# Edge attention: each off-diagonal block of the symmetric score matrix is computed once, stored in DRAM, and transposed for the mirrored block

A Trainium2 kernel in raw Bass, reviewed for correctness before it was run.

## The reference

~~~python
import numpy as np
import jax
import jax.numpy as jnp
def _softmax(x, axis=-1):
    return jax.nn.softmax(x, axis=axis)
def _gelu(x):
    return jax.nn.gelu(x, approximate=True)
def _silu(x):
    return jax.nn.silu(x)
def _sigmoid(x):
    return jax.nn.sigmoid(x)
def _layernorm(x, axis=-1, eps=1e-5):
    m = jnp.mean(x, axis=axis, keepdims=True)
    v = jnp.var(x, axis=axis, keepdims=True)
    return (x - m) / jnp.sqrt(v + eps)
def _scatter_add(tgt, idx, src, axis=0):
    return tgt.at[idx].add(src)
def _segment_sum(src, seg, n):
    return jax.ops.segment_sum(src, seg, n)
kernel_name = 'mk_adj_resnorm_d4_adj_512_c9a5fb'
def setup_inputs(seed: int = 0):
    np.random.seed(seed)
    _w = jnp.asarray
    def _rec_inputs():
        import jax
        import jax.numpy as jnp
        _gk = jax.random.key(seed)
        x = -0.0005207 + 1.001 * jax.random.normal(jax.random.fold_in(_gk, 1), (2708, 512), jnp.float32)
        _a = jax.random.bernoulli(jax.random.fold_in(_gk, 2), 0.00295421, (2708, 2708))
        _a = jnp.logical_or(_a, jnp.swapaxes(_a, -1, -2))
        _a = jnp.logical_or(_a, jnp.eye(2708, dtype=bool))
        _af = _a.astype(jnp.float32)
        adj = _af
        return x, adj
    x, adj = _rec_inputs()
    def _L0_gnn_setup():
        import jax, jax.numpy as jnp
        import numpy as np
        N = 4096
        INPUT_DIM = 512
        KEY_DIM = 64
        OUT_DIM = 512
        N_HEADS = 8
        def _xavier_normal(key, shape, gain):
            fan_in, fan_out = (shape[-2], shape[-1])
            std = gain * (2.0 / (fan_in + fan_out)) ** 0.5
            return jax.random.normal(key, shape, dtype=jnp.float32) * std
        key = jax.random.key(seed)
        kx, ka, kk, kq, kv, ko = jax.random.split(key, 6)
        gain = 2.0 ** 0.5
        node_matrix = jax.random.normal(kx, (N, INPUT_DIM), dtype=jnp.float32)
        adjacency_matrix = jax.random.randint(ka, (N, N), 0, 2).astype(jnp.float32)
        Wks = _xavier_normal(kk, (N_HEADS, INPUT_DIM, KEY_DIM), gain)
        Wqs = _xavier_normal(kq, (N_HEADS, INPUT_DIM, KEY_DIM), gain)
        Wvs = _xavier_normal(kv, (N_HEADS, INPUT_DIM, KEY_DIM), gain)
        Wo = _xavier_normal(ko, (N_HEADS, KEY_DIM, OUT_DIM), gain)
        return {'node_matrix': node_matrix, 'adjacency_matrix': adjacency_matrix, 'Wks': Wks, 'Wqs': Wqs, 'Wvs': Wvs, 'Wo': Wo}
    _L0_gnn_all = _L0_gnn_setup()
    _L0_gnn_in = {k: v for k, v in _L0_gnn_all.items() if k in ('Wks', 'Wqs', 'Wvs', 'Wo', )}
    del _L0_gnn_all
    def _L1_gnn_setup():
        import jax, jax.numpy as jnp
        import numpy as np
        N_NODES = 8192
        DIM = 512
        key = jax.random.key(seed)
        k1, k2, k3, k4 = jax.random.split(key, 4)
        x = jax.random.normal(k1, (N_NODES, DIM), dtype=jnp.float32)
        adj = jax.random.uniform(k2, (N_NODES, N_NODES), dtype=jnp.float32)
        bound = 1.0 / np.sqrt(DIM)
        W = jax.random.uniform(k3, (DIM, DIM), minval=-bound, maxval=bound, dtype=jnp.float32)
        b = jax.random.uniform(k4, (DIM,), minval=-bound, maxval=bound, dtype=jnp.float32)
        return {'x': x, 'adj': adj, 'W': W, 'b': b}
    _L1_gnn_all = _L1_gnn_setup()
    _L1_gnn_in = {k: v for k, v in _L1_gnn_all.items() if k in ('W', 'b', )}
    del _L1_gnn_all
    def _L2_gnn_setup():
        import jax, jax.numpy as jnp
        import numpy as np
        N = 8192
        D_IN = 512
        D_OUT = 512
        NEG_BIG = -9000000000000000.0
        key = jax.random.key(seed)
        kx, ka, kw, kb, kn, ke = jax.random.split(key, 6)
        x = jax.random.normal(kx, (N, D_IN), dtype=jnp.float32)
        adj = (jax.random.uniform(ka, (N, N)) > 0.9).astype(jnp.float32)
        stdv = 1.0 / np.sqrt(D_OUT)
        weight = jax.random.uniform(kw, (D_IN, D_OUT), minval=-stdv, maxval=stdv, dtype=jnp.float32)
        bias = jax.random.uniform(kb, (D_OUT,), minval=-stdv, maxval=stdv, dtype=jnp.float32)
        node_w = jax.random.uniform(kn, (D_IN, 1), minval=-1.0, maxval=1.0, dtype=jnp.float32)
        stdv_e = 1.0 / np.sqrt(D_IN)
        edge_w = jax.random.uniform(ke, (D_IN, D_IN), minval=-stdv_e, maxval=stdv_e, dtype=jnp.float32)
        return {'x': x, 'adj': adj, 'weight': weight, 'bias': bias, 'node_w': node_w, 'edge_w': edge_w}
    _L2_gnn_all = _L2_gnn_setup()
    _L2_gnn_in = {k: v for k, v in _L2_gnn_all.items() if k in ('weight', 'bias', 'node_w', 'edge_w', )}
    del _L2_gnn_all
    def _L3_gnn_setup():
        import jax, jax.numpy as jnp
        import numpy as np
        N = 8192
        D_IN = 512
        D_OUT = 512
        key = jax.random.key(seed)
        k1, k2, k3, k4 = jax.random.split(key, 4)
        x = jax.random.normal(k1, (N, D_IN), dtype=jnp.float32)
        adj = jax.random.uniform(k2, (N, N), dtype=jnp.float32)
        bound = 1.0 / np.sqrt(D_IN)
        W = jax.random.uniform(k3, (D_OUT, D_IN), minval=-bound, maxval=bound, dtype=jnp.float32)
        b = jax.random.uniform(k4, (D_OUT,), minval=-bound, maxval=bound, dtype=jnp.float32)
        return {'x': x, 'adj': adj, 'W': W, 'b': b}
    _L3_gnn_all = _L3_gnn_setup()
    _L3_gnn_in = {k: v for k, v in _L3_gnn_all.items() if k in ('W', 'b', )}
    del _L3_gnn_all
    return {
        "x": x,
        "adj": adj,
        "L0_gnn_Wks": _L0_gnn_in["Wks"],
        "L0_gnn_Wqs": _L0_gnn_in["Wqs"],
        "L0_gnn_Wvs": _L0_gnn_in["Wvs"],
        "L0_gnn_Wo": _L0_gnn_in["Wo"],
        "L1_gnn_W": _L1_gnn_in["W"],
        "L1_gnn_b": _L1_gnn_in["b"],
        "L2_gnn_weight": _L2_gnn_in["weight"],
        "L2_gnn_bias": _L2_gnn_in["bias"],
        "L2_gnn_node_w": _L2_gnn_in["node_w"],
        "L2_gnn_edge_w": _L2_gnn_in["edge_w"],
        "L3_gnn_W": _L3_gnn_in["W"],
        "L3_gnn_b": _L3_gnn_in["b"],
    }
def reference(x, adj, L0_gnn_Wks, L0_gnn_Wqs, L0_gnn_Wvs, L0_gnn_Wo, L1_gnn_W, L1_gnn_b, L2_gnn_weight, L2_gnn_bias, L2_gnn_node_w, L2_gnn_edge_w, L3_gnn_W, L3_gnn_b):
    import jax
    import jax.numpy as jnp
    def _L0_gnn_ref(node_matrix, adjacency_matrix, Wks, Wqs, Wvs, Wo):
        import jax, jax.numpy as jnp
        import numpy as np
        N = 4096
        INPUT_DIM = 512
        KEY_DIM = 64
        OUT_DIM = 512
        N_HEADS = 8
        def _xavier_normal(key, shape, gain):
            fan_in, fan_out = (shape[-2], shape[-1])
            std = gain * (2.0 / (fan_in + fan_out)) ** 0.5
            return jax.random.normal(key, shape, dtype=jnp.float32) * std
        n = adjacency_matrix.shape[0]
        adj = jnp.maximum(adjacency_matrix, jnp.eye(n, dtype=adjacency_matrix.dtype))
        keys = jnp.einsum('nj,hjk->hnk', node_matrix, Wks)
        queries = jnp.einsum('nj,hjk->hnk', node_matrix, Wqs)
        values = jnp.einsum('nj,hjk->hnk', node_matrix, Wvs)
        key_dim = Wks.shape[-1]
        atts = jnp.einsum('hqk,hmk->hqm', queries, keys) / key_dim ** 0.5
        atts = atts - 1e+16 * (1.0 - adj)[None, :, :]
        atts = jax.nn.softmax(atts, axis=-1)
        return jnp.einsum('hqm,hmk,hko->qo', atts, values, Wo)
    def _L1_gnn_ref(x, adj, W, b):
        import jax, jax.numpy as jnp
        import numpy as np
        N_NODES = 8192
        DIM = 512
        agg = jnp.matmul(adj, x)
        out = jnp.matmul(agg, W.T) + b
        return jax.nn.relu(out)
    def _L2_gnn_ref(x, adj, weight, bias, node_w, edge_w):
        import jax, jax.numpy as jnp
        import numpy as np
        N = 8192
        D_IN = 512
        D_OUT = 512
        NEG_BIG = -9000000000000000.0
        node_att = jax.nn.softmax(x @ node_w, axis=0)
        h = x @ edge_w
        e = h @ h.T
        e = jnp.where(adj > 0, e, NEG_BIG)
        edge_att = jax.nn.softmax(e, axis=1)
        combined_att = node_att * edge_att
        support = x @ weight
        output = adj * combined_att @ support
        return output + bias
    def _L3_gnn_ref(x, adj, W, b):
        import jax, jax.numpy as jnp
        import numpy as np
        N = 8192
        D_IN = 512
        D_OUT = 512
        a = adj + jnp.eye(adj.shape[0], dtype=adj.dtype)
        d = jnp.sum(a, axis=1) ** (-0.5)
        a_norm = d[:, None] * a * d[None, :]
        support = a_norm @ x
        out = support @ W.T + b
        out = jax.nn.relu(out)
        return out
    x = _layernorm(x + _L0_gnn_ref(x, adj, L0_gnn_Wks, L0_gnn_Wqs, L0_gnn_Wvs, L0_gnn_Wo), axis=-1)
    x = _layernorm(x + _L1_gnn_ref(x, adj, L1_gnn_W, L1_gnn_b), axis=-1)
    x = _layernorm(x + _L2_gnn_ref(x, adj, L2_gnn_weight, L2_gnn_bias, L2_gnn_node_w, L2_gnn_edge_w), axis=-1)
    x = _layernorm(x + _L3_gnn_ref(x, adj, L3_gnn_W, L3_gnn_b), axis=-1)
    return x
_drawn_inputs = setup_inputs
def setup_inputs(seed=0):
    import zlib
    import numpy as np
    out = dict(_drawn_inputs(seed))
    spreads = {}
    factors = {'L1_gnn_b': 5.702, 'L2_gnn_weight': 8.0, 'L2_gnn_node_w': 7.538, 'L3_gnn_b': 3.54}
    for name, (base, spread) in spreads.items():
        noise = np.random.default_rng([zlib.crc32(name.encode()), seed]).standard_normal(out[name].shape)
        drawn = base * np.exp(spread * noise) if base else spread * noise
        out[name] = jnp.asarray(drawn.astype(out[name].dtype))
    for name, factor in factors.items():
        out[name] = (out[name] * factor).astype(out[name].dtype)
    return out
~~~

## The kernel before

This version passed the check below.

Parts that the change does not touch are left out, as marked.

~~~python
from contextlib import ExitStack
import numpy as np
import concourse.bass as bass
from concourse import mybir
F32 = mybir.dt.float32
F16 = mybir.dt.float16
ALU = mybir.AluOpType
ACT = mybir.ActivationFunctionType
AX = mybir.AxisListType
P = 128
N = 2708
D = 512
H = 8
KD = 64
T = -(-N // P)
NP = T * P
LAST = N - (T - 1) * P
J = D // P
BANK = 512
CHUNK = 2 * BANK
CHUNKS = [(c, min(CHUNK, N - c)) for c in range(0, N, CHUNK)]
NC = len(CHUNKS)
GB = BANK // P
GROUPS = [list(range(g, min(g + GB, T))) for g in range(0, T, GB)]
NG = len(GROUPS)
assert NG == 2 * NC and T % 2 == 0 and N % P
X_S, W_S, Q_S, V_S, P_S, O_S = 16.0, 256.0, 16.0, 16.0, 1024.0, 16.0
XW = 1.0 / (X_S * W_S)
EPS = 1e-5
BIG0 = 1e16
BIG2 = -9000000000000000.0
def wait_apart(eng, sem, value, met):
    if not isinstance(value, int):
        value = eng.to_reg(value)
    eng.wait_ge(met, 1)
    eng.wait_ge(sem, value)
def rows_of(k):
    return P if k < T - 1 else LAST
class Scope:
    def __init__(self, nc, ctx, tag):
        self.nc, self.ctx, self.tag, self.sems = nc, ctx, tag, []
# ... lines 42 to 46 left out
    def sb(self, name, shape, dt=F32):
        return self.ctx.enter_context(self.nc.sbuf_tensor(f"{self.tag}_{name}", shape, dt))
    def ps(self, name, shape):
        return self.ctx.enter_context(self.nc.psum_tensor(f"{self.tag}_{name}", shape, F32))
    def sem(self, name):
        self.sems.append(self.nc.alloc_semaphore(f"{self.tag}_{name}"))
# ... lines 53 to 59 left out
class Weights:
# ... lines 61 to 74 left out
    def split_high(self, nc, act):
        for (_s, stage, high, _l), loaded in zip(self.parts, self.loaded):
            act.wait_ge(loaded, 16)
            nc.scalar.activation(high, stage, ACT.Copy, scale=W_S).then_inc(self.high_ready, 1)
    def split_low(self, nc, dve):
        for n, (_s, stage, high, low) in enumerate(self.parts):
# ... lines 81 to 83 left out
    def wait(self, pe, n):
        pe.wait_ge(self.low_ready, 2 * n + 2)
def pairs(eng, begin, end, step):
    turns = (end - begin) // 2
    with eng.Fori(0, turns) as i:
# ... lines 89 to 92 left out
def after(m, u):
    return (m, 1) if u == 0 else (m + 1, 0)
def project(nc, tag, x_rows, ident, weights, jobs, score=None, degrees=None, xt_rows=None, later=(),
            prefetch=()):
    with ExitStack() as ctx:
# ... lines 98 to 134 left out
        def _(sp):
# ... lines 136 to 142 left out
            def keep(m, u):
                if xt_rows is not None:
                    sp.wait_ge(xt_low, 2 * m + u + 1)
                    sp.dma_start(xt_rows[bass.ds((2 * m + u) * P, P), :],
                                 xt[:, u, :, :, :].rearrange("p a j r -> p (a j r)")) \
                        .then_inc(xt_stored[u], 16)
            def late(m, u):
                load(m, u)
                keep(*before(*before(m, u)))
# ... lines 152 to 168 left out
        def _(pe):
            def turn(m, u):
# ... lines 171 to 173 left out
                for j in range(J):
                    mm = nc.tensor.transpose(ps_t[:, u, j * P:(j + 1) * P],
                                             x_in[:, u, j * P:(j + 1) * P], ident[:, :])
                mm.then_inc(turned, 1)
            def multiply(m, u):
                pe.wait_ge(xt_low, 2 * m + u + 1)
                for n, (kind, wh, wl, _) in enumerate(jobs):
# ... lines 181 to 188 left out
                    else:
                        for c in range(J):
                            mm = product3(nc, ps_job[n][:, u, c * P:(c + 1) * P],
                                          lambda a, j: w[a][:, j, c * P:(c + 1) * P],
                                          lambda b, j: xt[:, u, b, j, :])
                    mm.then_inc(made, 1)
            def step(m, u):
                turn(*after(m, u))
# ... lines 197 to 203 left out
        def _(act):
            def split(m, u):
# ... lines 206 to 210 left out
                nc.scalar.activation(xt[:, u, 0, :, :], ps_t[:, u, :].rearrange("p (j r) -> p j r", j=J),
                                     ACT.Copy, scale=X_S).then_inc(xt_high, 1)
            def finish(m, u):
                t = 2 * m + u
# ... lines 215 to 233 left out
        def _(dve):
# ... lines 235 to 278 left out
            finish(T // 2 - 1, 1)
def before(m, u):
    return (m, 0) if u == 1 else (m - 1, 1)
def is_tile(m, u, t):
    return isinstance(m, int) and 2 * m + u == t
class Norm:
# ... lines 285 to 321 left out
    def store(self, sp, rows, m, u):
        sp.wait_ge(self.x_ready, 2 * m + u + 1)
        sp.dma_start(rows[bass.ds((2 * m + u) * P, P), :], self.out[:, u, :]).then_inc(self.stored[u], 16)
    def all_stored(self, sp):
        for u in range(2):
            sp.wait_ge(self.stored[u], 16 * (T // 2))
def attention(nc, x_rows, out_rows, xt_rows, adj_rows, kk, vv, wq, wo, ident):
    with ExitStack() as ctx:
# ... lines 330 to 371 left out
        EXTRA = {3: "ot", 4: "wo", 6: "q"}
        PER_TILE = NC * H
# ... lines 374 to 386 left out
        def highs(use, m, u):
            return 1 if is_tile(m, u, -1) else 2 * (2 * m + u) + {"ot": 1, "q": 2}[use] \
                - (1 if is_tile(m, u, T) else 0)
        def all_steps(eng, step, extra):
            def tile(m, u):
                first = is_tile(m, u, 0)
# ... lines 393 to 406 left out
        def _(sp):
# ... lines 408 to 416 left out
            load_xt(0)
            sp.dma_start(adj[:, 0, 0:N], adj_rows[0:P, :]).then_inc(adj_loaded[0], 16)
            spread(-1, 1)
            def tile(m, u):
                t = 2 * m + u
                last = is_tile(m, u, T - 1)
                if not is_tile(m, u, 0):
                    sp.wait_ge(slot_free, PER_TILE * t)
                if not last:
                    m1, u1 = after(m, u)
                    sp.dma_start(adj[:, u1, 0:N], adj_rows[bass.ds((t + 1) * P, P), :]) \
                        .then_inc(adj_loaded[u1], 16)
                    sp.wait_ge(misc_full, misc_of("q", *before(m, u)) + 1)
                    load_xt(t + 1)
                if not (isinstance(m, int) and m == 0):
                    sp.wait_ge(norm.mv_ready, t - 1)
                sp.dma_start(xres[:, u, :], x_rows[bass.ds(t * P, P), :]).then_inc(xres_loaded[u], 16)
                if not last:
                    spread(m, u)
# ... lines 436 to 444 left out
        def _(pool):
            nc.gpsimd.memset(adj[:, :, N:NP], 0.0).then_inc(pad_clear, 1)
            nc.gpsimd.memset(vv[:, :, :, P:P + 1], 1.0).then_inc(ones_ready, 1)
            norm.exponent(nc, pool)
            def bias(m, u):
                wait_apart(pool, diag_ready, 2 * m + u + 1, pad_clear)
                big = BIG0 * Q_S * Q_S
                nc.gpsimd.tensor_scalar(out=adj[:, u, 0:N], in0=adj[:, u, 0:N], scalar1=big, scalar2=-big,
                                        op0=ALU.mult, op1=ALU.add).then_inc(bias_ready, 1)
            def step(m, u, h, scores, _exp, _probs, tail):
                if tail and h == 2:
                    t, ou = 2 * m + u, 1 - u
# ... lines 457 to 473 left out
        def _(pe):
            def values(i, h, g):
# ... lines 476 to 484 left out
                return mm
            def step(m, u, h, scores, _exp, probs, tail):
                t = 2 * m + u
                i = t * H + h
                for c, (lo, width) in enumerate(CHUNKS):
                    if probs:
                        pe.wait_ge(exp_done, NC * (i - 2) + c + 1)
                        for g in (2 * c, 2 * c + 1):
# ... lines 493 to 495 left out
                            for k in GROUPS[g]:
                                r = rows_of(k)
                                mm = nc.tensor.transpose(ps_t[0:r, g % 2, (k % GB) * P:(k % GB + 1) * P],
                                                         sp_sb[:, h % 2, k * P:k * P + r], ident[:, :])
                            mm.then_inc(turned, 1)
                    if scores:
                        n, slot = PER_TILE * t + NC * h + c, (NC * h + c) % 2
                        if c == 0 and h == 0:
                            pe.wait_ge(q_spread, 64 * (t + 1))
                        if not (isinstance(n, int) and n < 2):
                            pe.wait_ge(slot_free, n - 1)
                        for a in range(2):
                            for z in range(0, width, BANK):
                                w = min(BANK, width - z)
                                mm = nc.tensor.matmul(slots[:, slot, z:z + w], q[:, u, h % 2, a, h // 2, :],
                                                      kk[:, h, lo + z:lo + z + w],
                                                      start=a == 0, stop=a == 1)
                        mm.then_inc(slot_full, 1)
                    if c == 0:
                        if tail:
# ... lines 516 to 522 left out
            def extra(use, m, u):
# ... lines 524 to 533 left out
                else:
                    pe.wait_ge(xt_loaded, 16 * (t + 2))
                    for c in range(J):
                        mm = product3(nc, ps_misc[:, c * P:(c + 1) * P],
                                      lambda a, j: wq[a][:, j, c * P:(c + 1) * P],
                                      lambda b, j: xt[:, b, j, :])
                mm.then_inc(misc_full, 1)
            pe.wait_ge(ones_ready, 1)
            all_steps(pe, step, extra)
        part_of = {"ot": (ot, O_S / V_S), "q": (q_raw, Q_S / 8.0 * XW)}
        @block.scalar
        def _(act):
# ... lines 546 to 567 left out
            def extra(use, m, u):
# ... lines 569 to 574 left out
                nc.scalar.activation(dst[:, 0, :, :], ps_misc[:, :].rearrange("p (j r) -> p j r", j=J),
                                     ACT.Copy, scale=scale).then_inc(misc_high, 1)
            all_steps(act, step, extra)
        @block.vector
        def _(dve):
            def step(m, u, h, scores, _exp, probs, tail):
                t = 2 * m + u
                i = t * H + h
                for c, (lo, width) in enumerate(CHUNKS):
# ... lines 584 to 590 left out
                    if scores:
                        if h == 0 and c == 0:
                            dve.wait_ge(bias_ready, t + 1)
                        wait_apart(dve, slot_full, PER_TILE * t + NC * h + c + 1, pad_clear)
                        nc.vector.tensor_tensor_reduce(
                            out=sp_sb[:, h % 2, lo:lo + width], in0=slots[:, (NC * h + c) % 2, 0:width],
                            in1=adj[:, u, lo:lo + width], scale=1.0 / (Q_S * Q_S), scalar=-3.0e38,
                            op0=ALU.add, op1=ALU.max, accum_out=mx[:, h % 2, c:c + 1]).then_inc(slot_free, 1)
                if scores:
                    dve.wait_ge(slot_free, PER_TILE * t + NC * (h + 1))
                    nc.vector.tensor_reduce(out=nmax[:, h % 2:h % 2 + 1], in_=mx[:, h % 2, :], axis=AX.X,
                                            op=ALU.max, negate=True).then_inc(nmax_ready, 1)
                    if h == 1 and not is_tile(m, u, T - 1):
                        diagonal(*after(m, u))
# ... lines 605 to 613 left out
            def extra(use, m, u):
                if use == "wo":
                    m1, u1 = before(m, u)
                    dve.wait_ge(misc_full, misc_of(use, m, u) + 1)
                    dve.wait_ge(xres_loaded[u1], 16 * m1 + 16)
                    norm.free(dve, m1, u1)
                    nc.vector.scalar_tensor_tensor(out=norm.r[:, :], in0=ps_misc[:, :], scalar=1.0 / (O_S * W_S),
                                                   in1=xres[:, u1, :], op0=ALU.mult, op1=ALU.add) \
                        .then_inc(misc_free, 1)
                    dve.wait_ge(misc_free, misc_of(use, m, u) + 1)
                    norm.statistics(nc, dve, 2 * m + u - 1)
                    return
                dve.wait_ge(misc_high, highs(use, m, u))
                dst, scale = part_of[use]
                nc.vector.scalar_tensor_tensor(
                    out=dst[:, 1, :, :], in0=ps_misc[:, :].rearrange("p (j r) -> p j r", j=J), scalar=scale,
                    in1=dst[:, 0, :, :], op0=ALU.mult, op1=ALU.subtract).then_inc(misc_free, 1)
            dve.wait_ge(pad_clear, 1)
            diagonal(0, 0)
            all_steps(dve, step, extra)
def edge_attention(nc, x_rows, out_rows, adj_rows, adj, ht, sup, z, bias_row, degree, ident):
    with ExitStack() as ctx:
        s = Scope(nc, ctx, "edge")
        bias = s.sb("bias", [P, N])
        junk = s.sb("junk", [P, N], F16)
        xres = s.sb("xres", [P, 2, D])
        sc = s.sb("scores", [P, 2, N])
        pt = [s.sb(f"pt_{a}", [P, 2, BANK], F16) for a in ("high", "low")]
        xb = s.sb("xb", [P, 2, D])
        mx, nmax = s.sb("mx", [P, NC]), s.sb("nmax", [P, 1])
        esum, ssum, rinv = s.sb("esum", [P, 2, NC]), s.sb("ssum", [P, 1]), s.sb("rinv", [P, 1])
        rscale = s.sb("rscale", [P, 2])
        z_max, z_all_max, z_neg_max = (s.sb(n, [P, 1]) for n in ("z_max", "z_all_max", "z_neg_max"))
        z_sum, z_all_sum, z_rinv = (s.sb(n, [P, 1]) for n in ("z_sum", "z_all_sum", "z_rinv"))
        z_exp, natt = s.sb("z_exp", [P, T]), s.sb("natt", [P, T])
        norm = Norm(s)
        slots = s.ps("slots", [P, 2, CHUNK])
        ps_t = s.ps("ps_t", [P, 2, BANK])
        ps_o = s.ps("ps_o", [P, 2, BANK])
        adj_loaded = [s.sem(f"adj_loaded{u}") for u in range(2)]
        xres_loaded = [s.sem(f"xres_loaded{u}") for u in range(2)]
        bias_ready = s.sem("bias_ready")
        slot_full = s.sem("slot_full")
        slot_free = s.sem("slot_free")
        nmax_ready = s.sem("nmax_ready")
        exp_done = s.sem("exp_done")
        weighed = s.sem("weighed")
        degree_ready = s.sem("degree_ready")
        ssum_ready = s.sem("ssum_ready")
        rinv_ready = s.sem("rinv_ready")
        rscale_ready = s.sem("rscale_ready")
        turned = s.sem("turned")
        pt_high = s.sem("pt_high")
        pt_low = s.sem("pt_low")
        used = s.sem("used")
        xb_ready = s.sem("xb_ready")
        r_ready = s.sem("r_ready")
        z_max_ready = s.sem("z_max_ready")
        z_all_max_ready = s.sem("z_all_max_ready")
        z_neg_max_ready = s.sem("z_neg_max_ready")
        z_exp_ready = s.sem("z_exp_ready")
        z_all_sum_ready = s.sem("z_all_sum_ready")
        z_rinv_ready = s.sem("z_rinv_ready")
        natt_ready = s.sem("natt_ready")
        block = ctx.enter_context(nc.Block())
        def tiles(eng, first, both, last):
            first(0, 0)
            both(0, 1)
            both(1, 0)
            pairs(eng, 3, T - 1, both)
            both(T // 2 - 1, 1)
            last(T // 2 - 1, 1)
        @block.sync
        def _(sp):
            def load(m, u):
                t = 2 * m + u
                if not (isinstance(m, int) and m == 0):
                    sp.wait_ge(weighed, NC * (t - 1))
                    sp.wait_ge(degree_ready, t - 1)
                    sp.dma_start(adj[:, u, :], adj_rows[bass.ds(t * P, P), :]).then_inc(adj_loaded[u], 16)
                    sp.wait_ge(xb_ready, t - 1)
                sp.dma_start(xres[:, u, :], x_rows[bass.ds(t * P, P), :]).then_inc(xres_loaded[u], 16)
            def late(m, u):
                load(m, u)
                if not is_tile(m, u, 2):
                    norm.store(sp, out_rows, *before(*before(*before(m, u))))
            load(0, 0)
            load(0, 1)
            late(1, 0)
            pairs(sp, 3, T - 1, late)
            late(T // 2 - 1, 1)
            for t in range(T - 3, T):
                norm.store(sp, out_rows, t // 2, t % 2)
            norm.all_stored(sp)
        @block.gpsimd
        def _(pool):
            norm.exponent(nc, pool)
            def prepare(m, u):
                t = 2 * m + u
                if not is_tile(m, u, 0):
                    wait_apart(pool, slot_free, NC * t, norm.power_ready)
                if not (isinstance(m, int) and m == 0):
                    wait_apart(pool, adj_loaded[u], 16 * m, norm.power_ready)
                nc.gpsimd.tensor_scalar(out=bias[:, :], in0=adj[:, u, :], scalar1=0.0, scalar2=BIG2 * Q_S * Q_S,
                                        op0=ALU.is_le, op1=ALU.mult).then_inc(bias_ready, 1)
                if not (isinstance(m, int) and m == 0):
                    pool.wait_ge(r_ready, t - 1)
                pool.wait_ge(xres_loaded[u], 16 * m + 16)
                nc.gpsimd.tensor_tensor(out=xb[:, u, :], in0=xres[:, u, :], in1=bias_row[:, :], op=ALU.add) \
                    .then_inc(xb_ready, 1)
            def both(m, u):
                prepare(m, u)
                norm.finish(nc, pool, *before(*before(m, u)))
            prepare(0, 0)
            pool.wait_ge(z_max_ready, 1)
            nc.gpsimd.partition_all_reduce(z_all_max[:, :], z_max[:, :], P, bass.bass_isa.ReduceOp.max) \
                .then_inc(z_all_max_ready, 1)
            prepare(0, 1)
            pool.wait_ge(z_exp_ready, 1)
            nc.gpsimd.partition_all_reduce(z_all_sum[:, :], z_sum[:, :], P, bass.bass_isa.ReduceOp.add) \
                .then_inc(z_all_sum_ready, 1)
            both(1, 0)
            both(1, 1)
            pairs(pool, 4, T, both)
            norm.finish(nc, pool, T // 2 - 1, 0)
            norm.finish(nc, pool, T // 2 - 1, 1)
        @block.tensor
        def _(pe):
            def scores(m, u, c):
                t, (lo, width) = 2 * m + u, CHUNKS[c]
                n, slot = NC * t + c, (NC * u + c) % 2
                if not (isinstance(n, int) and n < 2):
                    pe.wait_ge(slot_free, n - 1)
                banks = [(z, min(BANK, width - z)) for z in range(0, width, BANK)]
                terms = [(a, b, j) for j in range(J) for a, b in ((0, 0), (0, 1), (1, 0))]
                for k, (a, b, j) in enumerate(terms):
                    for z, w in banks:
                        mm = nc.tensor.matmul(slots[:, slot, z:z + w], ht[a][:, j, bass.ds(t * P, P)],
                                              ht[b][:, j, lo + z:lo + z + w],
                                              start=k == 0, stop=k == len(terms) - 1)
                mm.then_inc(slot_full, 1)
            def turn(m, u, g):
                t = 2 * m + u
                n = NG * t + g
                if g % 2 == 0:
                    pe.wait_ge(weighed, NC * t + g // 2 + 1)
                if not (isinstance(n, int) and n < 2):
                    pe.wait_ge(pt_low, n - 1)
                for k in GROUPS[g]:
                    r = rows_of(k)
                    mm = nc.tensor.transpose(ps_t[0:r, g % 2, (k % GB) * P:(k % GB + 1) * P],
                                             sc[:, u, k * P:k * P + r], ident[:, :])
                mm.then_inc(turned, 1)
            def multiply(m, u, g):
                t = 2 * m + u
# ... lines 769 to 771 left out
                for k in GROUPS[g]:
                    r = rows_of(k)
                    for a, b in ((0, 0), (0, 1), (1, 0)):
                        mm = nc.tensor.matmul(
                            ps_o[:, u, :], pt[a][0:r, g % 2, (k % GB) * P:(k % GB + 1) * P],
                            sup[b][0:r, k, :], start=k == 0 and a + b == 0,
                            stop=k == T - 1 and a == 1)
                mm.then_inc(used, 1)
            def products(m, u):
                for g in range(NG):
                    multiply(m, u, g)
                    if g + 2 < NG:
                        turn(m, u, g + 2)
            def first(m, u):
                for c in range(NC):
                    scores(m, u, c)
            def both(m, u):
                for c in range(NC - 1):
                    scores(m, u, c)
                turn(*before(m, u), 0)
                turn(*before(m, u), 1)
                scores(m, u, NC - 1)
                products(*before(m, u))
            def last(m, u):
                turn(m, u, 0)
                turn(m, u, 1)
                products(m, u)
            tiles(pe, first, both, last)
        @block.scalar
        def _(act):
            def exp(m, u, c):
                t, (lo, width) = 2 * m + u, CHUNKS[c]
                if c == 0:
                    act.wait_ge(nmax_ready, t + 1)
                    if not (isinstance(m, int) and m == 0):
                        act.wait_ge(ssum_ready, t - 1)
                nc.scalar.activation(sc[:, u, lo:lo + width], sc[:, u, lo:lo + width], ACT.Exp,
                                     bias=nmax[:, :], accum_out=esum[:, u, c:c + 1]).then_inc(exp_done, 1)
            def high(m, u, g):
                n = NG * (2 * m + u) + g
                act.wait_ge(turned, n + 1)
                if not (isinstance(n, int) and n < 2):
                    act.wait_ge(used, n - 1)
                w = P * len(GROUPS[g])
                nc.scalar.activation(pt[0][:, g % 2, 0:w], ps_t[:, g % 2, 0:w], ACT.Copy, scale=P_S) \
                    .then_inc(pt_high, 1)
            def sum_degree(m, u):
                t = 2 * m + u
                if not (isinstance(m, int) and m == 0):
                    act.wait_ge(adj_loaded[u], 16 * m)
                if not is_tile(m, u, 0):
                    act.wait_ge(degree_ready, t)
                nc.scalar.activation(junk[:, :], adj[:, u, :], ACT.Copy, accum_out=degree[:, bass.ds(t, 1)]) \
                    .then_inc(degree_ready, 1)
            def first(m, u):
                for c in range(NC):
                    exp(m, u, c)
                act.wait_ge(z_all_max_ready, 1)
                nc.scalar.mul(z_neg_max[:, :], z_all_max[:, :], -1.0).then_inc(z_neg_max_ready, 1)
                act.wait_ge(z_neg_max_ready, 1)
                nc.scalar.activation(z_exp[:, :], z[:, :], ACT.Exp, bias=z_neg_max[:, :],
                                     accum_out=z_sum[:, :]).then_inc(z_exp_ready, 1)
            def both(m, u):
                back = before(m, u)
                sum_degree(*back)
                high(*back, 0)
                for c in range(NC):
                    high(*back, 2 * c + 1)
                    exp(m, u, c)
                    if 2 * c + 2 < NG:
                        high(*back, 2 * c + 2)
            def last(m, u):
                sum_degree(m, u)
                for g in range(NG):
                    high(m, u, g)
            tiles(act, first, both, last)
        @block.vector
        def _(dve):
            def mask(m, u, c):
                t, (lo, width) = 2 * m + u, CHUNKS[c]
                if c == 0:
                    dve.wait_ge(bias_ready, t + 1)
                wait_apart(dve, slot_full, NC * t + c + 1, norm.power_ready)
                nc.vector.tensor_tensor_reduce(
                    out=sc[:, u, lo:lo + width], in0=slots[:, (NC * u + c) % 2, 0:width],
                    in1=bias[:, lo:lo + width], scale=1.0 / (Q_S * Q_S), scalar=-3.0e38,
                    op0=ALU.add, op1=ALU.max, accum_out=mx[:, c:c + 1]).then_inc(slot_free, 1)
                if c == NC - 1:
                    dve.wait_ge(slot_free, NC * (t + 1))
                    if not is_tile(m, u, 0):
                        dve.wait_ge(exp_done, NC * t)
                    nc.vector.tensor_reduce(out=nmax[:, :], in_=mx[:, :], axis=AX.X, op=ALU.max, negate=True) \
                        .then_inc(nmax_ready, 1)
            def weigh(m, u, c):
                t, (lo, width) = 2 * m + u, CHUNKS[c]
                dve.wait_ge(exp_done, NC * t + c + 1)
                nc.vector.tensor_tensor(out=sc[:, u, lo:lo + width], in0=sc[:, u, lo:lo + width],
                                        in1=adj[:, u, lo:lo + width], op=ALU.mult).then_inc(weighed, 1)
            def scale(m, u):
                t = 2 * m + u
# ... lines 872 to 892 left out
                                               in1=xb[:, u, :], op0=ALU.mult, op1=ALU.add).then_inc(r_ready, 1)
                dve.wait_ge(r_ready, t + 1)
                norm.statistics(nc, dve, t)
            def first(m, u):
                for c in range(NC):
                    mask(m, u, c)
                for c in range(NC):
                    weigh(m, u, c)
            def node_attention():
                dve.wait_ge(z_all_sum_ready, 1)
                nc.vector.reciprocal(z_rinv[:, :], z_all_sum[:, :]).then_inc(z_rinv_ready, 1)
                dve.wait_ge(z_rinv_ready, 1)
                nc.vector.tensor_scalar(out=natt[:, :], in0=z_exp[:, :], scalar1=z_rinv[:, :], scalar2=None,
                                        op0=ALU.mult).then_inc(natt_ready, 1)
                dve.wait_ge(natt_ready, 1)
            def both(m, u):
                back = before(m, u)
                for c in range(NC - 1):
                    mask(m, u, c)
                low(*back, 0)
                mask(m, u, NC - 1)
                for c in range(NC):
                    low(*back, 2 * c + 1)
                    if 2 * c + 2 < NG:
                        low(*back, 2 * c + 2)
                    weigh(m, u, c)
                if is_tile(m, u, 1):
                    node_attention()
                    scale(*back)
                scale(m, u)
                finish(*back)
# ... lines 924 to 930 left out
def columns_of(adj_cols, t):
    return adj_cols[bass.ds(t, 1), :, :, :].rearrange("o p k q -> (o p) k q")
def aggregate(nc, tag, x_rows, out_rows, adj_cols, a32, y, bias_row, ident, dcol=None):
    with ExitStack() as ctx:
        s = Scope(nc, ctx, tag)
# ... lines 936 to 949 left out
        def _(sp):
            def load(m, u):
                t = 2 * m + u
                if not (isinstance(m, int) and m == 0):
                    sp.wait_ge(narrowed, t - 1)
                    sp.dma_start(a32[:, u, :, :], columns_of(adj_cols, t)).then_inc(adj_loaded[u], 16)
                    sp.wait_ge(r_ready, t - 1)
                sp.dma_start(xres[:, u, :], x_rows[bass.ds(t * P, P), :]).then_inc(xres_loaded[u], 16)
            def late(m, u):
                load(m, u)
                norm.store(sp, out_rows, *before(*before(m, u)))
# ... lines 961 to 973 left out
        def _(act):
            def step(m, u):
                if not (isinstance(m, int) and m == 0):
                    act.wait_ge(adj_loaded[u], 16 * m)
                    act.wait_ge(summed, 2 * m + u - 1)
                nc.scalar.activation(a16[:, u, :, :], a32[:, u, :, :], ACT.Copy).then_inc(narrowed, 1)
            step(0, 0)
            step(0, 1)
            pairs(act, 2, T, step)
        @block.tensor
        def _(pe):
            def step(m, u):
                t = 2 * m + u
                pe.wait_ge(narrowed if dcol is None else diag_ready, t + 1)
                if not (isinstance(m, int) and m == 0):
                    pe.wait_ge(biased, t - 1)
                for k in range(T):
                    r = rows_of(k)
                    for b in range(2):
                        mm = nc.tensor.matmul(ps[:, u, :], a16[0:r, u, k, :], y[b][0:r, k, :],
                                              start=k == 0 and b == 0, stop=k == T - 1 and b == 1)
                mm.then_inc(summed, 1)
            step(0, 0)
            step(0, 1)
            pairs(pe, 2, T, step)
        @block.vector
        def _(dve):
            def identity(m, u):
                t = 2 * m + u
                dve.wait_ge(narrowed, t + 1)
                part = a16[:, u, bass.ds(t, 1), :].rearrange("p o q -> p (o q)")
                nc.vector.tensor_tensor(out=part, in0=part, in1=ident[:, :], op=ALU.add).then_inc(diag_ready, 1)
            def step(m, u):
                t = 2 * m + u
                dve.wait_ge(summed, t + 1)
                scale = 1.0 / V_S if dcol is None else dcol[:, bass.ds(t, 1)]
                nc.vector.scalar_tensor_tensor(out=act_in[:, :], in0=ps[:, u, :], scalar=scale,
                                               in1=bias_row[:, :], op0=ALU.mult, op1=ALU.add).then_inc(biased, 1)
                dve.wait_ge(biased, t + 1)
                dve.wait_ge(xres_loaded[u], 16 * m + 16)
                norm.free(dve, m, u)
                nc.vector.scalar_tensor_tensor(out=norm.r[:, :], in0=act_in[:, :], scalar=0.0,
                                               in1=xres[:, u, :], op0=ALU.max, op1=ALU.add).then_inc(r_ready, 1)
                dve.wait_ge(r_ready, t + 1)
                norm.statistics(nc, dve, t)
            if dcol is None:
                step(0, 0)
                pairs(dve, 1, T, step)
            else:
                def both(m, u):
                    identity(*after(m, u))
                    step(m, u)
                identity(0, 0)
                both(0, 0)
                pairs(dve, 1, T - 1, both)
                step(T // 2 - 1, 1)
def build(nc, x, adj, adj_cols, wk, wq, wv, wo, w1, b1, w2, b2, node_w, edge_w, w3, b3, out, stop=99):
    xt_rows = nc.dram_tensor("xt_rows", [NP, 2 * D], F16).ap()
    x1, x2, x3 = (nc.dram_tensor(f"x{n}", [NP, D], F32).ap() for n in (1, 2, 3))
    with ExitStack() as outer:
        g = Scope(nc, outer, "all")
        ident = g.sb("ident", [P, P])
        b1_row, b2_row, b3_row, node_row = (g.sb(n, [P, D]) for n in ("b1_row", "b2_row", "b3_row", "node_row"))
        z, degree = g.sb("z", [P, T]), g.sb("degree", [P, T])
        dy, dout = g.sb("dy", [P, T]), g.sb("dout", [P, T])
        cleared, made = g.sem("cleared"), g.sem("made")
        with nc.Block() as block:
            @block.gpsimd
            def _(pool):
                nc.gpsimd.memset(ident[:, :], 0.0).then_inc(cleared, 1)
                nc.gpsimd.memset(z[:, :], -3.0e38).then_inc(made, 1)
                pool.wait_ge(cleared, 1)
                nc.gpsimd.affine_select(out=ident[:, :], in_=ident[:, :], compare_op=ALU.not_equal, fill=1.0,
                                        base=0, pattern=[[-1, P]], channel_multiplier=1).then_inc(made, 1)
        def parts(s, name):
            return [s.sb(f"{name}_{a}", [P, J, D], F16) for a in ("high", "low")]
        def split_rows(y):
            return lambda t, bank: [(bank, y[0][:, bass.ds(t, 1), :].rearrange("p o n -> p (o n)"),
# ... lines 1052 to 1076 left out
        with ExitStack() as ctx:
# ... lines 1078 to 1080 left out
            project(nc, "p1", x1, ident, [(w1, *w)], [("rows", *w, split_rows(y))],
                    prefetch=[(a32[:, t, :, :], columns_of(adj_cols, t)) for t in range(2)])
            aggregate(nc, "a1", x1, x2, adj_cols, a32, y, b1_row, ident)
        if stop == 1:
            return x2
        with ExitStack() as ctx:
            s = Scope(nc, ctx, "l2")
            ht = [s.sb(f"ht{a}", [P, J, NP], F16) for a in range(2)]
            sup = [s.sb(f"sup{a}", [P, T, D], F16) for a in range(2)]
            adj_tiles = s.sb("adj_tiles", [P, 2, N])
            with ExitStack() as inner:
                w = Scope(nc, inner, "l2w")
                edge, support = parts(w, "edge"), parts(w, "support")
                def columns(t, bank):
                    return [(bank.rearrange("p (c r) -> p c r", c=J), ht[0][:, :, bass.ds(t * P, P)],
                             ht[1][:, :, bass.ds(t * P, P)], Q_S * XW)]
                project(nc, "p2", x2, ident, [(edge_w, *edge), (w2, *support)],
                        [("cols", *edge, columns), ("rows", *support, split_rows(sup))], score=(node_row, z),
                        prefetch=[(adj_tiles[:, t, :], adj[t * P:(t + 1) * P, :]) for t in range(2)])
            edge_attention(nc, x2, x3, adj, adj_tiles, ht, sup, z, b2_row, degree, ident)
        if stop == 2:
            return x3
        with ExitStack() as ctx:
            s = Scope(nc, ctx, "l3")
            y, w = [s.sb(f"y{a}", [P, T, D], F16) for a in range(2)], parts(s, "w")
            a32 = s.sb("adj32", [P, 2, T, P])
            project(nc, "p3", x3, ident, [(w3, *w)], [("rows", *w, split_rows(y))], degrees=(degree, dy, dout),
                    prefetch=[(a32[:, t, :, :], columns_of(adj_cols, t)) for t in range(2)])
            aggregate(nc, "a3", x3, out, adj_cols, a32, y, b3_row, ident, dcol=dout)
def kernel(x, adj, L0_gnn_Wks, L0_gnn_Wqs, L0_gnn_Wvs, L0_gnn_Wo, L1_gnn_W, L1_gnn_b, L2_gnn_weight,
           L2_gnn_bias, L2_gnn_node_w, L2_gnn_edge_w, L3_gnn_W, L3_gnn_b):
    import concourse.bacc as bacc
    from concourse.bass_utils import run_bass_kernel_spmd
    def heads(w):
        return np.asarray(w).transpose(1, 0, 2).reshape(D, D)
    def padded(a, shape):
        out = np.zeros(shape, np.float32)
# ... lines 1118 to 1132 left out
    args = {k: nc.dram_tensor(f"in_{k}", v.shape, F32, kind="ExternalInput").ap() for k, v in arrays.items()}
    out = nc.dram_tensor("out_rows", (NP, D), F32, kind="ExternalOutput").ap()
# ... lines 1135 to 1138 left out
~~~

## The change

The edge scores `h @ h.T` are symmetric, so a row tile in band `b` (eight tiles per band) needs matmuls only for its chunks `c >= b`. The unmasked scores right of the diagonal band are copied from PSUM into `raw` by the Scalar engine and stored in a DRAM tensor `scores_rows`. Later bands load the matching columns into `mirror`, and the Tensor engine transposes them into the score slots instead of running 12 matmuls per bank. New semaphores (`raw_copied`, `raw_stored`, `mirrored`) order the copy, the store, the reload and the reuse of the slots.

~~~diff
--- before.py
+++ after.py
@@ -22,8 +22,10 @@
 NC = len(CHUNKS)
 GB = BANK // P
 GROUPS = [list(range(g, min(g + GB, T))) for g in range(0, T, GB)]
 NG = len(GROUPS)
+CT = CHUNK // P
+assert NC == 3 and T > 2 * CT + 1
 assert NG == 2 * NC and T % 2 == 0 and N % P
 X_S, W_S, Q_S, V_S, P_S, O_S = 16.0, 256.0, 16.0, 16.0, 1024.0, 16.0
 XW = 1.0 / (X_S * W_S)
 EPS = 1e-5
@@ -630,17 +632,19 @@
                     in1=dst[:, 0, :, :], op0=ALU.mult, op1=ALU.subtract).then_inc(misc_free, 1)
             dve.wait_ge(pad_clear, 1)
             diagonal(0, 0)
             all_steps(dve, step, extra)
-def edge_attention(nc, x_rows, out_rows, adj_rows, adj, ht, sup, z, bias_row, degree, ident):
+def edge_attention(nc, x_rows, out_rows, scores_rows, adj_rows, adj, ht, sup, z, bias_row, degree, ident):
     with ExitStack() as ctx:
         s = Scope(nc, ctx, "edge")
         bias = s.sb("bias", [P, N])
         junk = s.sb("junk", [P, N], F16)
         xres = s.sb("xres", [P, 2, D])
         sc = s.sb("scores", [P, 2, N])
         pt = [s.sb(f"pt_{a}", [P, 2, BANK], F16) for a in ("high", "low")]
         xb = s.sb("xb", [P, 2, D])
+        raw = s.sb("raw", [P, N - CHUNK])
+        mirror = s.sb("mirror", [P, 2, 2 * CT, P])
         mx, nmax = s.sb("mx", [P, NC]), s.sb("nmax", [P, 1])
         esum, ssum, rinv = s.sb("esum", [P, 2, NC]), s.sb("ssum", [P, 1]), s.sb("rinv", [P, 1])
         rscale = s.sb("rscale", [P, 2])
         z_max, z_all_max, z_neg_max = (s.sb(n, [P, 1]) for n in ("z_max", "z_all_max", "z_neg_max"))
@@ -667,8 +671,11 @@
         pt_low = s.sem("pt_low")
         used = s.sem("used")
         xb_ready = s.sem("xb_ready")
         r_ready = s.sem("r_ready")
+        raw_copied = s.sem("raw_copied")
+        raw_stored = s.sem("raw_stored")
+        mirrored = [s.sem(f"mirrored{u}") for u in range(2)]
         z_max_ready = s.sem("z_max_ready")
         z_all_max_ready = s.sem("z_all_max_ready")
         z_neg_max_ready = s.sem("z_neg_max_ready")
         z_exp_ready = s.sem("z_exp_ready")
@@ -677,13 +684,16 @@
         natt_ready = s.sem("natt_ready")
         block = ctx.enter_context(nc.Block())
         def tiles(eng, first, both, last):
             first(0, 0)
-            both(0, 1)
-            both(1, 0)
-            pairs(eng, 3, T - 1, both)
-            both(T // 2 - 1, 1)
+            both(0, 1, 0)
+            both(1, 0, 0)
+            for band in range(NC):
+                pairs(eng, max(3, band * CT), min((band + 1) * CT, T - 1), lambda m, u: both(m, u, band))
+            both(T // 2 - 1, 1, NC - 1)
             last(T // 2 - 1, 1)
+        def copies(t, band):
+            return (2 * t, CT + t, 3 * CT)[band]
         @block.sync
         def _(sp):
             def load(m, u):
                 t = 2 * m + u
@@ -692,17 +702,38 @@
                     sp.wait_ge(degree_ready, t - 1)
                     sp.dma_start(adj[:, u, :], adj_rows[bass.ds(t * P, P), :]).then_inc(adj_loaded[u], 16)
                     sp.wait_ge(xb_ready, t - 1)
                 sp.dma_start(xres[:, u, :], x_rows[bass.ds(t * P, P), :]).then_inc(xres_loaded[u], 16)
-            def late(m, u):
+            def store_raw(m, u, band):
+                if band < NC - 1:
+                    t = 2 * m + u
+                    sp.wait_ge(raw_copied, copies(t, band) + NC - 1 - band)
+                    sp.dma_start(scores_rows[bass.ds(t * P, P), (band + 1) * CHUNK:N],
+                                 raw[:, band * CHUNK:]).then_inc(raw_stored, 16)
+            def load_mirror(m, u, band):
+                if band > 0:
+                    t, k = 2 * m + u, band * CT
+                    w = LAST if is_tile(m, u, T - 1) else P
+                    sp.wait_ge(raw_stored, 16 * k)
+                    sp.wait_ge(slot_full, NC * (t - 1))
+                    sp.dma_start(mirror[:, u, 0:k, 0:w],
+                                 scores_rows[0:k * P, bass.ds(t * P, w)].rearrange("(k p) q -> p k q", p=P)) \
+                        .then_inc(mirrored[u], 16)
+            def late(m, u, last_band, band):
                 load(m, u)
+                store_raw(*before(m, u), last_band)
+                load_mirror(m, u, band)
                 if not is_tile(m, u, 2):
                     norm.store(sp, out_rows, *before(*before(*before(m, u))))
             load(0, 0)
             load(0, 1)
-            late(1, 0)
-            pairs(sp, 3, T - 1, late)
-            late(T // 2 - 1, 1)
+            store_raw(0, 0, 0)
+            late(1, 0, 0, 0)
+            pairs(sp, 3, CT, lambda m, u: late(m, u, 0, 0))
+            for band in range(1, NC):
+                late(band * CT // 2, 0, band - 1, band)
+                pairs(sp, band * CT + 1, min((band + 1) * CT, T - 1), lambda m, u: late(m, u, band, band))
+            late(T // 2 - 1, 1, NC - 1, NC - 1)
             for t in range(T - 3, T):
                 norm.store(sp, out_rows, t // 2, t % 2)
             norm.all_stored(sp)
         @block.gpsimd
@@ -738,13 +769,25 @@
             norm.finish(nc, pool, T // 2 - 1, 0)
             norm.finish(nc, pool, T // 2 - 1, 1)
         @block.tensor
         def _(pe):
-            def scores(m, u, c):
+            def scores(m, u, c, band):
                 t, (lo, width) = 2 * m + u, CHUNKS[c]
                 n, slot = NC * t + c, (NC * u + c) % 2
                 if not (isinstance(n, int) and n < 2):
                     pe.wait_ge(slot_free, n - 1)
+                if c == 0 and band < 2 and not is_tile(m, u, 0):
+                    pe.wait_ge(raw_copied, 2 * t - 1 if band == 0 else 2 * CT - 1)
+                if c == 1 and not is_tile(m, u, 0):
+                    pe.wait_ge(raw_copied, copies(t, band))
+                if c < band:
+                    if c == 0:
+                        pe.wait_ge(mirrored[u], 16 * (m - CT // 2 + 1))
+                    for k in range(CT):
+                        mm = nc.tensor.transpose(slots[:, slot, k * P:(k + 1) * P],
+                                                 mirror[:, u, c * CT + k, :], ident[:, :])
+                    mm.then_inc(slot_full, 1)
+                    return
                 banks = [(z, min(BANK, width - z)) for z in range(0, width, BANK)]
                 terms = [(a, b, j) for j in range(J) for a, b in ((0, 0), (0, 1), (1, 0))]
                 for k, (a, b, j) in enumerate(terms):
                     for z, w in banks:
@@ -783,15 +826,15 @@
                     if g + 2 < NG:
                         turn(m, u, g + 2)
             def first(m, u):
                 for c in range(NC):
-                    scores(m, u, c)
-            def both(m, u):
+                    scores(m, u, c, 0)
+            def both(m, u, band):
                 for c in range(NC - 1):
-                    scores(m, u, c)
+                    scores(m, u, c, band)
                 turn(*before(m, u), 0)
                 turn(*before(m, u), 1)
-                scores(m, u, NC - 1)
+                scores(m, u, NC - 1, band)
                 products(*before(m, u))
             def last(m, u):
                 turn(m, u, 0)
                 turn(m, u, 1)
@@ -814,8 +857,16 @@
                     act.wait_ge(used, n - 1)
                 w = P * len(GROUPS[g])
                 nc.scalar.activation(pt[0][:, g % 2, 0:w], ps_t[:, g % 2, 0:w], ACT.Copy, scale=P_S) \
                     .then_inc(pt_high, 1)
+            def copy_raw(m, u, c, band):
+                if c > band:
+                    t, (lo, width) = 2 * m + u, CHUNKS[c]
+                    act.wait_ge(slot_free, NC * t + c + 1)
+                    if c == band + 1 and not is_tile(m, u, 0):
+                        act.wait_ge(raw_stored, 16 * t)
+                    nc.scalar.activation(raw[:, lo - CHUNK:lo - CHUNK + width],
+                                         slots[:, (NC * u + c) % 2, 0:width], ACT.Copy).then_inc(raw_copied, 1)
             def sum_degree(m, u):
                 t = 2 * m + u
                 if not (isinstance(m, int) and m == 0):
                     act.wait_ge(adj_loaded[u], 16 * m)
@@ -823,19 +874,23 @@
                     act.wait_ge(degree_ready, t)
                 nc.scalar.activation(junk[:, :], adj[:, u, :], ACT.Copy, accum_out=degree[:, bass.ds(t, 1)]) \
                     .then_inc(degree_ready, 1)
             def first(m, u):
+                for c in range(1, NC):
+                    copy_raw(m, u, c, 0)
                 for c in range(NC):
                     exp(m, u, c)
                 act.wait_ge(z_all_max_ready, 1)
                 nc.scalar.mul(z_neg_max[:, :], z_all_max[:, :], -1.0).then_inc(z_neg_max_ready, 1)
                 act.wait_ge(z_neg_max_ready, 1)
                 nc.scalar.activation(z_exp[:, :], z[:, :], ACT.Exp, bias=z_neg_max[:, :],
                                      accum_out=z_sum[:, :]).then_inc(z_exp_ready, 1)
-            def both(m, u):
+            def both(m, u, band):
                 back = before(m, u)
                 sum_degree(*back)
+                copy_raw(m, u, 1, band)
                 high(*back, 0)
+                copy_raw(m, u, 2, band)
                 for c in range(NC):
                     high(*back, 2 * c + 1)
                     exp(m, u, c)
                     if 2 * c + 2 < NG:
@@ -904,9 +959,9 @@
                 dve.wait_ge(z_rinv_ready, 1)
                 nc.vector.tensor_scalar(out=natt[:, :], in0=z_exp[:, :], scalar1=z_rinv[:, :], scalar2=None,
                                         op0=ALU.mult).then_inc(natt_ready, 1)
                 dve.wait_ge(natt_ready, 1)
-            def both(m, u):
+            def both(m, u, _band):
                 back = before(m, u)
                 for c in range(NC - 1):
                     mask(m, u, c)
                 low(*back, 0)
@@ -1028,8 +1083,9 @@
                 pairs(dve, 1, T - 1, both)
                 step(T // 2 - 1, 1)
 def build(nc, x, adj, adj_cols, wk, wq, wv, wo, w1, b1, w2, b2, node_w, edge_w, w3, b3, out, stop=99):
     xt_rows = nc.dram_tensor("xt_rows", [NP, 2 * D], F16).ap()
+    scores_rows = nc.dram_tensor("scores_rows", [2 * CHUNK, N], F32).ap()
     x1, x2, x3 = (nc.dram_tensor(f"x{n}", [NP, D], F32).ap() for n in (1, 2, 3))
     with ExitStack() as outer:
         g = Scope(nc, outer, "all")
         ident = g.sb("ident", [P, P])
@@ -1096,9 +1152,9 @@
                              ht[1][:, :, bass.ds(t * P, P)], Q_S * XW)]
                 project(nc, "p2", x2, ident, [(edge_w, *edge), (w2, *support)],
                         [("cols", *edge, columns), ("rows", *support, split_rows(sup))], score=(node_row, z),
                         prefetch=[(adj_tiles[:, t, :], adj[t * P:(t + 1) * P, :]) for t in range(2)])
-            edge_attention(nc, x2, x3, adj, adj_tiles, ht, sup, z, b2_row, degree, ident)
+            edge_attention(nc, x2, x3, scores_rows, adj, adj_tiles, ht, sup, z, b2_row, degree, ident)
         if stop == 2:
             return x3
         with ExitStack() as ctx:
             s = Scope(nc, ctx, "l3")
~~~

## The check

The check is the build for the chip, then a run in the instruction-level simulator with its race detector on. The run must end, and the outputs must be finite and agree with the reference within bounds. The ways it can end:

A. it passes
B. a data race: two accesses to the same memory (SBUF, PSUM or DRAM) that nothing orders, a PSUM bank conflict among them
C. a semaphore race: a wait that different increments can meet, or an increment or clear that is not ordered with a wait and can change what the wait sees
D. deadlock or hang: instructions wait on each other for ever, whether the build finds the cycle, the simulator stops, or the run times out
E. NaN or inf turns up in an output or on the way
F. wrong values: finite, but they differ from the reference by more than the check allows
G. a read of memory that was never written or still holds another tile's data, or an access out of bounds
H. the build refuses the kernel: no space, an operand or instruction that the hardware rules do not allow, or a check of the builder such as low-precision accumulation
I. the chip stops the program with an error

## The review, before the run

Constants: T=22, LAST=20, CT=8, and the chunks are 1024, 1024 and 660 wide. Bands hold tiles 0–7, 8–15 and 16–21.

**Trip cover.** `tiles` runs 0, 1, 2, then `pairs` over 3..7, 8..15 and 16..20, then 21. Two of these ranges are odd. The lines of `pairs` that would handle an odd tail are not shown. However, the passing version already calls `pairs(dve, 1, T, step)` with 21 tiles, so the tail must be handled. SP covers 2, 3..7, 8, 9..15, 16, 17..20, 21. It stores the previous tile with the right band, including tile 7 in `late(4, 0, 0, 1)` and tile 15 in `late(8, 0, 1, 2)`.

**PSUM slots.** A slot now has a second reader, `copy_raw`. It waits for `slot_free` at `NC * t + c + 1`, so the Vector engine has finished with those banks.
- The next writer of chunk n's slot is n+2.
- For c=0 the old occupant is chunk 1 of t-1. The wait is `2 * t - 1` in band 0 and 15 at t=8; band 2 needs none, since chunk 1 of tile 15 is not copied.
- For c=1 the old occupant is chunk 2 of t-1. `copies(t, band)` gives 2t, 8+t or 24, which is 16 at t=8 and 24 at t=16, both exact.
- For c=2 the occupant is chunk 0, which is never copied.
- Both waits stand before the early return for mirrored chunks.

**raw.** The first copy of tile t waits `raw_stored` >= 16t. The store waits 2t+2 or 9+t copies. Only one store is therefore in flight, so no mix of increments can meet a wait. Columns agree: `raw[:, band * CHUNK:]` is 1684 or 660 wide, like its destination.

**scores_rows.** Band 1 reads rows 0–1023 after 128 on `raw_stored`; band 2 reads rows 0–2047 after 256. Every byte read has been stored. Stores of tiles 8–14, which may overlap band 1 loads, start at row 1024 and are disjoint.

**mirror.** A reload waits `slot_full` >= 3(t-1), so the transposes of t-2 are done. The Tensor engine waits `16 * (m - CT // 2 + 1)`: 16 at t=8, 80 at t=16, the fifth load on `mirrored[0]`. Tile 21 loads 20 columns; the other 108 still hold finite data from tile 19 and affect only padding rows. All 128 contracted partitions are written.

**Layout and numerics.** The transpose gives `slots[q, k*P+p] = e[(c*CT+k)*P+p, t*P+q]`, the wanted entry by symmetry. The term set (0,0), (0,1), (1,0) is symmetric, and `raw` is an unscaled fp32 copy taken before masking. Four fp32 transposes per bank already occur in `ps_t`.

**Deadlock.** `copy_raw(t,1)` sits ahead of `high(t-1,0)`. It needs `mask(t,1)`, which precedes `low(t-1,0)` on the Vector engine, and the store of t-1, which needs only work of earlier tiles. `copy_raw(t,2)` follows `high(t-1,0)`, which lets `low(t-1,0)` and then `mask(t,2)` proceed. The Tensor engine reaches `scores(t,2)` after two `turn` calls that need only `weighed` for t-1 and earlier `pt_low`. The first store, `store_raw(0, 0, 0)`, is issued before tile 2's load and unblocks tile 1. No cycle found.

**Space.** Shared rows take about 9 KB, `ht`, `sup` and `adj_tiles` 112 KB, and the edge tensors 73 KB including the new 23 KB. `Norm` probably adds about 6 KB. The total of about 201 KB fits the roughly 208 KiB that the Trainium skill's page "SBUF — State Buffer" gives as usable. PSUM stays at eight banks.

Least trust: the slot hand-over at the band boundaries (t=8 and t=16), where the copy count per tile changes. The numbers close there. SBUF room and the dynamically offset three-dimensional mirror DMA are the remaining unknowns.

A 0.86, B 0.03, C 0.02, D 0.03, E 0.01, F 0.02, G 0.01, H 0.02, I 0.00

Forecast: A

## The result

The version passed the check.

## Why

The new path has three stages: Scalar copies a score chunk from PSUM into `raw`, SP stores it in `scores_rows`, and later SP loads it into `mirror` for the Tensor engine to transpose. Each hand-over has its own semaphore, and the counts close with T=22, CT=8, NC=3.

**Score slots.** Chunk n = 3t+c takes the slot of chunk n-2. For c=0 that is chunk 1 of tile t-1, and for c=1 it is chunk 2 of t-1. For c=2 it is chunk 0 of the same tile, which is never copied.
- The c=0 wait is `2 * t - 1 if band == 0 else 2 * CT - 1`. At t=8 it is 15, the number of tile 7's chunk 1 copy.
- The c=1 wait uses `return (2 * t, CT + t, 3 * CT)[band]`. It gives 16 at t=8 and 24 at t=16, the exact totals.
- At t=8 and t=16 the order also follows from `mirrored`: the load waits for the store of the tile before, and that store waits for all of that tile's copies. For the mirrored chunks the slot waits are therefore a second guard.

**`raw` and its semaphore.** The first copy of tile t waits for `raw_stored` at `16 * t`, and the store of t waits for that tile's copies. One store is therefore in flight at a time, and no other store's increments can fill the count.

**`scores_rows`.** Band 1 reads rows 0–1023 in columns 1024–2047. Band 2 reads rows 0–2047 from column 2048 on. Both lie inside what was stored. `sp.wait_ge(raw_stored, 16 * k)` asks for 128 or 256, which is every row read.
- In `late`, `store_raw(*before(m, u), last_band)` stands ahead of `load_mirror(m, u, band)`. At tile 8 only tiles 0–6 have been stored by earlier calls, so the count can reach 112. With the two lines swapped, SP would wait for 128 in front of its own store of tile 7 and never reach it (not run).
- With `band` in place of `last_band` there, tile 7 would store only columns from 2048 on. Band 1 would then read bytes of `scores_rows` that were never written (not run).

**`mirror`.** A reload waits for `slot_full` at `NC * (t - 1)`, so all transposes of tile t-2, which used the same half, are done. The Tensor engine waits for `16 * (m - CT // 2 + 1)`. That is 16 at t=8 and 80 at t=16, where five even tiles (8, 10, 12, 14, 16) have been loaded on `mirrored[0]`. Tile 21 uses `w = LAST`. A full width of 128 would start at column 2688 and run past 2708 (not run).

**Engine order.** On Scalar, `copy_raw(m, u, 2, band)` comes after `high(*back, 0)`. On Vector, `low(*back, 0)` comes before `mask(m, u, NC - 1)`. If the copy stood before `high`, Scalar would wait for the last mask while Vector, standing earlier at `low`, waited for Scalar (not run). This takes `low` to wait for `pt_high`; its body is left out.

**Values.** The copy is unscaled fp32 taken from PSUM, so the mask and the scale by `1.0 / (Q_S * Q_S)` are applied afterwards to direct and mirrored chunks alike. The terms (0,0), (0,1), (1,0) form the same set when rows and columns swap. Only the order of the sums differs.

The result shows that the kernel builds, is clean under the race detector and meets the bounds. It does not show the output error or the SBUF left over. It does not show whether the change makes the kernel faster.

## On a chip

Nothing shown ran on a chip, so speed and fp32 rounding in the Tensor engine there stay open. The DRAM round trip rests on waiting for full completion counts, which the Trainium skill's page "DMA: Bandwidth & Descriptors" gives as the point at which the data has landed.

## The review in hindsight

The forecast was right. The main step was working out which chunk occupied each slot before, and then putting numbers on the waits at t=8 and t=16, where the copies per tile drop from two to one and then to none. The review also checked that both waits stand before the early return, and that only one store is in flight on `raw_stored`. It did not note that at t=8 and t=16 the wait on `mirrored` already implies those copies. There a wait for fewer copies would do no harm, while a wait for more copies than are made by then would hang (not run).

One gap is real. The deadlock paragraph says the store of t-1 "needs only work of earlier tiles" and does not walk SP's own order. SP runs `load(m, u)` before that store, and `load_mirror` after it. The first is harmless, because its waits concern tiles up to t-2. The second order is essential at tiles 8 and 16, where the load needs the store just issued. The review lists that store under trip cover but does not say that its place ahead of the load is what prevents a hang.

The SBUF total was an estimate because `Norm` is left out. The build settles that it fits but gives no figure.

## What to carry to other kernels

When a buffer gains a second reader, find the previous occupant of the slot for each case and check that the next writer waits for that reader too, directly or through a chain of waits, with numbers at every point where the count per trip changes. When data goes out to DRAM and comes back, check that every byte read was stored. Check also that the load waits for the stores' full count, and, where one queue holds both, that the store is issued before the wait for it. Keep one transfer in flight per semaphore, or wait for the full count of all that are in flight on it, since a partial count does not tell which bytes have landed.
